# A change to a kernel

A Trainium2 kernel in raw Bass. Each change is traced through the code before it is run; then its result is given, and at the end why.

## The inputs

From the reference program:

~~~python
kernel_name = 'mk_perceiver_d2_seqx_r8_306e96'
~~~

The reference program's inputs, by name, type and shape:

~~~text
x: float32 [64, 32, 256]
ctx_2048: float32 [64, 257, 256]
itok_BxS_0_1023: int32 [64, 32]
mask_Bx1xSxS_fk0: float32 [64, 1, 32, 32]
L0_xattn_Wq: float32 [256, 256]
L0_xattn_Wk: float32 [256, 256]
L0_xattn_Wv: float32 [256, 256]
L0_xattn_Wo: float32 [256, 256]
L0_xattn_gate: float32 [1, 32, 1, 1]
L0_attn_Wq: float32 [256, 256]
L0_attn_bq: float32 [256]
L0_attn_Wk: float32 [256, 256]
L0_attn_bk: float32 [256]
L0_attn_Wv: float32 [256, 256]
L0_attn_bv: float32 [256]
L0_attn_Wo: float32 [256, 256]
L0_attn_bo: float32 [256]
L0_ffn_w1: float32 [1024, 256]
L0_ffn_g1: float32 [256]
L0_ffn_w2: float32 [1024, 256]
L0_ffn_g2: float32 [256]
L0_ffn_w3: float32 [256, 1024]
L0_ffn_g3: float32 [1024]
L1_xattn_W_kvc: float32 [256, 64]
L1_xattn_W_dq: float32 [256, 96]
L1_xattn_W_uq: float32 [96, 2048]
L1_xattn_W_qr: float32 [96, 1024]
L1_xattn_W_uk: float32 [64, 2048]
L1_xattn_W_kr: float32 [64, 64]
L1_xattn_W_uv: float32 [64, 2048]
L1_xattn_W_o: float32 [2048, 256]
L1_attn_Wq: float32 [256, 256]
L1_attn_bq: float32 [256]
L1_attn_Wk: float32 [256, 256]
L1_attn_bk: float32 [256]
L1_attn_Wv: float32 [256, 256]
L1_attn_bv: float32 [256]
L1_attn_Wo: float32 [256, 256]
L1_attn_bo: float32 [256]
L1_attn_truth_gate: float32 [1]
L1_attn_balance_gate: float32 [1]
L1_attn_order_gate: float32 [1]
L1_attn_justice_gate: float32 [1]
L1_attn_harmony_gate: float32 [1]
L1_ffn_router_w: float32 [8, 256]
L1_ffn_gate_w: float32 [8, 512, 256]
L1_ffn_up_w: float32 [8, 512, 256]
L1_ffn_down_w: float32 [8, 256, 512]
~~~

## The kernel

This version passes the check below. Parts that the changes do not touch are left out, as marked.

~~~python
from contextlib import ExitStack
import numpy as np
import concourse.bass as bass
from concourse import mybir
F32 = mybir.dt.float32
BF16 = mybir.dt.bfloat16
I32 = mybir.dt.int32
ALU = mybir.AluOpType
ACT = mybir.ActivationFunctionType
AX = mybir.AxisListType
P = 128
HID = 256
KT = HID // P
B = 64
S = 32
NT = B * S // P
BT = P // S
LC = 257
# ... lines 19 to 23 left out
NEG = -1e30
ATANH_HALF = 0.5493061443340549
G0, HA, D0 = 8, 4, 8
FF = 1024
NE, IE = 8, 512
KVC, QC, R = 64, 96, 64
NH1 = 16
G1 = NH1 // HA
LAYERS = 6
class Signal:
    def __init__(self, sem, per, base=0):
        self.sem, self.per, self.base = sem, per, base
    def at(self, turn, count):
        return turn * self.per + (count + self.base)
class Chain:
    def __init__(self, sem, per):
        self.sem, self.per = sem, per
        self.turn, self.n = 0, 0
    def at(self, turn):
        self.turn, self.n = turn, 0
    def link(self, eng, ins):
        self.n += 1
        ins.then_inc(self.sem, 1)
        eng.wait_ge(self.sem, self.turn * self.per + self.n)
    def end(self):
        assert self.n == self.per, (str(self.sem), self.n, self.per)
def spread(ap, axis, n):
    v = ap.unsqueeze(axis)
    shape = list(v.shape)
    shape[axis] = n
    return v.to_broadcast(shape)
def build(nc, d, out):
    root = ExitStack()
    def signal(name, per=1):
        return Signal(root.enter_context(nc.semaphore(name)), per)
    risen = {}
    def shared(name, per, turns):
        sem, base = risen[name] if name in risen else (root.enter_context(nc.semaphore(name)), 0)
        risen[name] = (sem, base + per * turns)
        return Signal(sem, per, base)
    def chain(name, per):
        return Chain(root.enter_context(nc.semaphore(name)), per)
    def keep(name, shape, dt=F32):
        return root.enter_context(nc.sbuf_tensor(name, shape, dt))
    ps = root.enter_context(nc.psum_tensor("ps", [P, 8, 512], F32))
# ... lines 69 to 74 left out
    ident = keep("ident", [P, P])
# ... lines 76 to 84 left out
    def layer_wait(eng, n, tiles):
        eng.wait_ge(tile_done.sem, tile_done.at(n * NT + tiles, 0))
# ... lines 87 to 106 left out
    def add_to_x(dve, n, t, y):
        x_link.at(n * NT + t)
        x_link.link(dve, dve.tensor_tensor(x_all[:, t, :], y, x_all[:, t, :], ALU.add))
        finish_tile(dve, n + 1, t)
# ... lines 111 to 113 left out
            def sb(name, shape, dt=F32):
                return mem.enter_context(nc.sbuf_tensor(name, shape, dt))
            phases.append(make(sb))
    def adapter_attention(sb):
# ... lines 118 to 139 left out
        cT = [sb(f"a_cT{j}", [P, KT, LC]) for j in range(2)]
# ... lines 141 to 145 left out
        pr = [sb(f"a_pr{j}", [P, G0, LC]) for j in range(2)]
        pT = [sb(f"a_pT{j}", [P, 2, 2, P]) for j in range(2)]
# ... lines 148 to 158 left out
        ot = sb("a_ot", [P, 2, KT, P])
# ... lines 160 to 169 left out
        k_psum, k_out = shared("k_psum", 2, B), signal("a_k_out", 2)
        v_psum, v_out = shared("v_psum", 1, B), shared("v_out", 1, B)
        score_psum, max_ready, self_out = shared("score_psum", 4, B), shared("max_ready", 4, B), signal("a_self_out", 4)
        exp_done, self_sub, self_exp = shared("exp_done", 4, B), shared("both_self_sub_v_psum", 1, B), shared("both_self_exp_v_ready", 1, B)
        sum_link = chain("a_sum_link", 2)
        ratio_ready, scaled, ra_ready = shared("both_ratio_ready_sub_done_r2_done", 1, B), shared("both_scaled_exp_done_z_half", 1, B), shared("both_ra_ready_p_ready_z_ready", 1, B)
# ... lines 176 to 178 left out
        pv_psum, st_done, w_done, o_out = (shared("pv_psum", 4, B), signal("a_st_done"), signal("a_w_done"),
                                           shared("o_out", 1, B))
        ot_ready, y_psum = shared("ot_ready", 1, NT), shared("y_psum", 1, NT)
        QK_BANK = ((1, 2), (3, 4))
        VS_BANK, VT_BANK = (5, 6), 5
        Y_BANK = (1, 3)
        S_BANK, T_BANK, P_BANK, O_BANK = (0, 2), (4, 5), 6, 7
# ... lines 186 to 239 left out
        def scalar(act):
# ... lines 241 to 314 left out
            def stage(t, j, first=False):
                if not first:
                    act.wait_ge(y_psum.sem, y_psum.at(t - 1, 0))
                act.activation(ot[:, j, :, :], oT_all[:, :, tile_cols(t)], ACT.Copy).then_inc(ot_ready.sem, 1)
# ... lines 319 to 323 left out
        def vector(dve):
# ... lines 325 to 398 left out
            def combine(b, j):
                dve.wait_ge(pv_psum.sem, pv_psum.at(b, 4))
                dve.wait_ge(r_out.sem, r_out.at(b, 1))
                dve.tensor_tensor(ow[:, :, :, :].rearrange("p m h q -> p m (h q)"),
                                  ps[:, O_BANK, 0:HID].rearrange("p (m x) -> p m x", m=KT), r4[j][:, :, :], ALU.mult)\
                    .then_inc(w_done.sem, 1)
                dve.wait_ge(w_done.sem, w_done.at(b, 1))
                dve.tensor_reduce(oT_all[:, :, bass.ds(b * S, S)], ow[:, :, :, :].rearrange("p m h q -> p m q h"), AX.X,
                                  ALU.add).then_inc(o_out.sem, 1)
# ... lines 408 to 432 left out
        def tensor(pe):
# ... lines 434 to 486 left out
            def values(b, j):
                pe.wait_ge(k_out.sem, k_out.at(b, 2))
                for c in range(2):
                    for k in range(KT):
                        ins = pe.matmul(ps[:, P_BANK, c * HID:c * HID + HID], lhsT=cT[j][:, k, c * P:c * P + P],
                                        rhs=wvg[:, k, :], start=(k == 0), stop=(k == KT - 1))
                ins.then_inc(v_psum.sem, 1)
# ... lines 494 to 534 left out
            def weigh(b, j, u):
# ... lines 536 to 539 left out
                for c in range(2):
                    for k in range(2):
                        g = 2 * u + k
                        m = g // HA
                        ins = pe.matmul(ps[rows(g), O_BANK, m * P:m * P + P], lhsT=v[j][:, c, g * S:g * S + S],
                                        rhs=pT[u % 2][:, k, c, :], start=(m == 0 and c == 0), stop=(m == 1 and c == 1),
                                        skip_group_check=True)
                ins.then_inc(pv_psum.sem, 1)
            def weigh_shares(b, j, pair):
                pe.wait_ge(st_out.sem, st_out.at(b, 1))
                pe.wait_ge(vb_loaded[j].sem, vb_loaded[j].at(pair + 1, 0))
                for m in range(KT):
                    dst = ps[:, O_BANK, m * P:m * P + P]
                    pe.matmul(dst, lhsT=vbd[j][:, m, :], rhs=pTs[:, m, :], start=False, stop=False, skip_group_check=True)
                    ins = pe.matmul(dst, lhsT=vt[j][:, m * P:m * P + P], rhs=pTt[:, :], start=False, stop=(m == 0),
                                    skip_group_check=True)
# ... lines 556 to 587 left out
            def project(t, j):
                pe.wait_ge(ot_ready.sem, ot_ready.at(t, 1))
                layer_wait(pe, n + 1, t - 1)
                for m in range(KT):
                    ins = pe.matmul(ps[:, Y_BANK[j], 0:HID], lhsT=ot[:, j, m, :], rhs=wo[:, m, :], start=(m == 0),
                                    stop=(m == KT - 1))
                ins.then_inc(y_psum.sem, 1)
# ... lines 595 to 599 left out
    def self_attention(sb):
        n = 1
        NH, DH = 4, 64
# ... lines 603 to 607 left out
        same = sb("b_same", [P, P])
# ... lines 609 to 614 left out
        sm = sb("b_sm", [P, NH])
        ri = sb("b_ri", [P, NH])
        pT = sb("b_pT", [P, NH, P])
        oT = sb("b_oT", [P, KT, P])
        w_loaded = shared("w_loaded", 16 * 6, 1)
        xn_ready, xT_psum, xT_ready = shared("xn_ready", 1, NT), shared("xT_psum", 1, NT), shared("xT_ready", 1, NT)
        qk_psum, qk_ready, v_psum, v_ready = (shared("qk_psum", 1, NT), shared("qk_ready", 4, NT), shared("both_self_sub_v_psum", 1, NT),
                                              shared("both_self_exp_v_ready", 1, NT))
        s_psum, sub_done, exp_done, p_ready = (shared("s_psum", 1, NT), shared("both_ratio_ready_sub_done_r2_done", 1, NT), shared("both_scaled_exp_done_z_half", 1, NT),
                                               shared("both_ra_ready_p_ready_z_ready", 1, NT))
        pT_psum, pT_ready, o_psum, o_ready, y_psum = (shared("pT_psum", 1, NT), shared("pT_ready", 1, NT), shared("o_psum", 1, NT),
                                                      shared("both_st_psum_o_ready_kn_out", 1, NT), shared("y_psum", 1, NT))
        link = chain("b_link", 4)
# ... lines 628 to 633 left out
        def scalar(act):
# ... lines 635 to 646 left out
            def values_out(t):
                act.wait_ge(v_psum.sem, v_psum.at(t, 1))
                act.wait_ge(o_psum.sem, o_psum.at(t, 0))
                act.activation(v[:, :], ps[:, 2, 0:HID], ACT.Copy).then_inc(v_ready.sem, 1)
            def back(t, more=True):
                act.wait_ge(sub_done.sem, sub_done.at(t, 1))
                act.activation(sc[:, :, :], sc[:, :, :], ACT.Exp).then_inc(exp_done.sem, 1)
# ... lines 654 to 668 left out
        def vector(dve):
# ... lines 670 to 674 left out
            def softmax(t, first=False):
# ... lines 676 to 688 left out
                dve.wait_ge(exp_done.sem, exp_done.at(t, 1))
# ... lines 690 to 694 left out
            def add(t):
                dve.wait_ge(y_psum.sem, y_psum.at(t, 1))
# ... lines 697 to 707 left out
        def tensor(pe):
            pe.wait_ge(w_loaded.sem, w_loaded.at(1, 0))
            def front(t):
# ... lines 711 to 725 left out
                pe.matmul(ps[:, 2, 0:HID], lhsT=ones[0:1, :], rhs=bvo[0:1, 0, :], start=False, stop=True)\
                    .then_inc(v_psum.sem, 1)
# ... lines 728 to 734 left out
            def back(t):
# ... lines 736 to 747 left out
                layer_wait(pe, n + 1, t)
                for k in range(KT):
                    pe.matmul(ps[:, 7, 0:HID], lhsT=oT[:, k, :], rhs=wo[:, k, :], start=(k == 0), stop=False)
                pe.matmul(ps[:, 7, 0:HID], lhsT=ones[0:1, :], rhs=bvo[0:1, 1, :], start=False, stop=True)\
                    .then_inc(y_psum.sem, 1)
# ... lines 753 to 759 left out
    def ternary_ffn(sb):
# ... lines 761 to 793 left out
        link, tlink, ylink = chain("c_link", 8), chain("c_tlink", 7), chain("c_ylink", 1)
# ... lines 795 to 798 left out
        nh_ready, nhT_psum, nhT_ready, y_psum = (shared("both_nh_ready_ln_in", 1, NT), shared("both_nhT_psum_ln_done", 1, NT), shared("both_nhT_ready_sc_ready", 1, NT),
# ... lines 800 to 814 left out
        def scalar(act):
# ... lines 816 to 825 left out
            def front(t):
                act.wait_ge(nxT_psum.sem, nxT_psum.at(t, 1))
                act.activation(nxT[:, :, :, :], ps16[:, 0, 0:512].rearrange("p (g k c) -> p g k c", g=2, k=KT),
                               ACT.Copy).then_inc(nxT_ready.sem, 1)
            def back(t, more=True):
# ... lines 831 to 839 left out
                act.wait_ge(y_psum.sem, y_psum.at(t, 0))
# ... lines 841 to 848 left out
        def vector(dve):
# ... lines 850 to 914 left out
            def add(t):
                dve.wait_ge(y_psum.sem, y_psum.at(t, 1))
# ... lines 917 to 932 left out
        def tensor(pe):
# ... lines 934 to 954 left out
            def back(t):
# ... lines 956 to 960 left out
                layer_wait(pe, n + 1, t)
# ... lines 962 to 964 left out
                ins.then_inc(y_psum.sem, 1)
# ... lines 966 to 972 left out
    def latent_attention(sb):
# ... lines 974 to 977 left out
        wuv = sb("d_wuv", [P, NH1, KVC])
# ... lines 979 to 982 left out
        kw = sb("d_kw", [P, KT, P])
        vo = sb("d_vo", [P, 2, HA, HID])
# ... lines 985 to 992 left out
        cT = [sb(f"d_cT{j}", [P, KT, LC]) for j in range(2)]
        own3 = sb("d_own3", [G1, G1])
        ks = sb("d_ks", [P, LC])
        qs = sb("d_qs", [P, BT, HA, S])
        kc = [sb(f"d_kc{j}", [P, LC]) for j in range(2)]
        qc = [sb(f"d_qc{j}", [P, G1, BT, HA, S]) for j in range(2)]
        vc = [sb(f"d_vc{j}", [P, 2, KVC]) for j in range(2)]
        v3 = [sb(f"d_v3{j}", [G1, G1, KVC]) for j in range(2)]
        dist = [sb(f"d_dist{j}", [P, LC]) for j in range(2)]
        wm = sb("d_wm", [P, LC])
        tick = sb("d_tick", [P, 1])
        st = [sb(f"d_st{j}", [P, 2, LC]) for j in range(2)]
        mx = [sb(f"d_mx{j}", [P, 2]) for j in range(2)]
        nm = [sb(f"d_nm{j}", [P, 2]) for j in range(2)]
        pr = [sb(f"d_pr{j}", [P, G1, LC]) for j in range(2)]
        sm = [sb(f"d_sm{j}", [P, G1]) for j in range(2)]
# ... lines 1009 to 1018 stand in the diff
        qc_psum, qc_ready = signal("d_qc_psum"), signal("d_qc_ready")
        seg_link = chain("d_seg_link", 2)
        ctx_loaded = [shared(f"ctx_loaded{j}", 16, B // 2) for j in range(2)]
        k_psum, k_half, k_ready = shared("k_psum", 1, B), signal("d_k_half"), signal("d_k_ready")
        q_psum, q_half, q_ready = signal("d_q_psum"), signal("d_q_half"), signal("d_q_ready")
        v_psum, v_out = shared("v_psum", 1, B), shared("v_out", 1, B)
        score_psum, masked, max_ready, exp_done = (shared("score_psum", 2, B), signal("d_masked", 4),
                                                   shared("max_ready", 2, B), shared("exp_done", 2, B))
        wm_link, dist_ready = chain("d_wm_link", 1), signal("d_dist_ready")
# ... lines 1028 to 1037 stand in the diff
        LOOKBACK = 8
        HALF = R // 2
        ROTARY = ((slice(KVC, KVC + HALF), slice(KVC + HALF, P)), (slice(KVC + HALF, P), slice(KVC, KVC + HALF)))
        def sp(eng):
            for dst, name in ((wdq[:], "d_wdq"), (wuq[:], "d_wuq"), (wuk[:], "d_wuk"), (wuv[:], "d_wuv"),
                              (wo[:], "d_wo"), (wkvcT[:], "d_wkvcT"), (wkr[:], "d_wkr"),
                              (qw[:, :, KVC:P], "d_wqr"), (own3[:], "d_own3"),
                              (kw[:, :, 0:KVC], "d_wkvc"), (krope[:], "d_krope"), (qrope[:], "d_qrope"),
                              (keyno[:], "d_keyno"), (seg[:], "d_seg")):
                eng.dma_start(dst, d[name]).then_inc(w_loaded.sem, 16)
            for j in range(2):
# ... lines 1049 to 1055 stand in the diff
            for b in range(BT):
                step(b, b, 0, (b + 1) // 2)
            with eng.Fori(0, (B - 4 * BT) // (2 * BT)) as i:
                for o in range(2 * BT):
# ... lines 1060 to 1062 left out
        def pool(eng):
            low = slice(KVC, P)
            def key_sum(b, j):
                eng.wait_ge(k_half.sem, k_half.at(b, 1))
                eng.tensor_tensor(kc[j][low, :], kc[j][low, :], ks[low, :], ALU.add).then_inc(k_ready.sem, 1)
            def query_sum(n, s, g):
# ... lines 1069 to 1083 stand in the diff
            act.wait_ge(fold_psum.sem, fold_psum.at(0, 1))
            act.activation(qw[:, :, 0:KVC], ps[0:QC, 0:2, :].rearrange("p a (h c) -> p (a h) c", c=KVC), ACT.Copy)
            act.activation(kw[:, :, KVC:P], ps[:, 2, 0:P].rearrange("p (k r) -> p k r", k=KT), ACT.Copy)
            act.activation(vo[:, :, :, :].rearrange("p a h n -> p (a h n)"),
                           ps[:, 3:7, :].rearrange("p a n -> p (a n)"), ACT.Copy).then_inc(fold_out.sem, 1)
            def input_out(t, j):
                act.wait_ge(xT_psum.sem, xT_psum.at(t, 1))
                act.activation(xnT[:, j, :, :], ps[:, 0, 0:HID].rearrange("p (k c) -> p k c", k=KT), ACT.Copy)\
                    .then_inc(xT_ready.sem, 1)
            def latent_out(t):
                act.wait_ge(qc_psum.sem, qc_psum.at(t, 1))
                act.activation(qcT[:, tile_cols(t)], ps[0:QC, 1, 0:P], ACT.Copy).then_inc(qc_ready.sem, 1)
# ... lines 1096 to 1098 left out
            with act.Fori(0, NT // 2 - 1) as i:
# ... lines 1100 to 1103 left out
            def distances(b, j, first):
                if not first:
                    act.wait_ge(wm_link.sem, b - 1)
                act.activation(dist[j][:, :], keyno[:, :], ACT.Abs, bias=segf[:, bass.ds(b, 1)])\
                    .then_inc(dist_ready.sem, 1)
            def turn_out(b, u, first=False):
                act.wait_ge(t_psum.sem, t_psum.at(b, u + 1))
                if not first:
# ... lines 1112 to 1117 stand in the diff
                    act.wait_ge(max_ready.sem, max_ready.at(b, u + 1))
                    if u == 0 and not first:
                        act.wait_ge(t_psum.sem, t_psum.at(b - 1, 0))
                    for k in range(2):
                        g = 2 * u + k
# ... lines 1123 to 1128 stand in the diff
                    distances(b + 1, 1 - j, isinstance(b, int) and b == 0)
# ... lines 1130 to 1155 stand in the diff
            seg_link.at(0)
            seg_link.link(dve, dve.tensor_copy(segf[:, :], seg[:, :]))
            seg_link.link(dve, dve.tensor_scalar(segf[:, :], segf[:, :], LOOKBACK / 2, -1.0, ALU.subtract, ALU.mult))
            with dve.Fori(0, NT // 2) as i:
# ... lines 1160 to 1162 left out
            def keys_out(b, j, first):
                dve.wait_ge(k_psum.sem, k_psum.at(b, 1))
                if not first:
                    dve.wait_ge(k_ready.sem, k_ready.at(b, 0))
                    dve.wait_ge(score_psum.sem, score_psum.at(b - 1, 0))
                dve.tensor_tensor(kc[j][:, :], ps[:, P_BANK, 0:LC], krope[:, 0, :], ALU.mult)
                for at, to in ROTARY:
                    ins = dve.tensor_tensor(ks[to, :], ps[at, P_BANK, 0:LC], krope[at, 1, :], ALU.mult)
                ins.then_inc(k_half.sem, 1)
            def queries_out(n, s, g, first):
                dve.wait_ge(q_psum.sem, q_psum.at(n, 1))
                if not first:
                    dve.wait_ge(q_ready.sem, q_ready.at(n, 0))
                src = ps[:, P_BANK, :].rearrange("p (e b q) -> p b e q", e=HA, b=BT)
                dve.tensor_tensor(qc[s][:, g, :, :, :], src, spread(spread(qrope[:, 0, :], 1, BT), 2, HA), ALU.mult)
                for at, to in ROTARY:
                    ins = dve.tensor_tensor(qs[to, :, :, :], src[at], spread(spread(qrope[at, 1, :], 1, BT), 2, HA),
                                            ALU.mult)
                ins.then_inc(q_half.sem, 1)
            def values_out(b, j, first):
                dve.wait_ge(v_psum.sem, v_psum.at(b, 1))
                if not first:
                    dve.wait_ge(pv_psum.sem, pv_psum.at(b - 1, 0))
                dve.tensor_copy(vc[j][:, :, :], ps[:, T_BANK[1], P:2 * P].rearrange("p (c e) -> p c e", c=2))
                dve.tensor_tensor(v3[j][:, :, :], spread(ps[0:G1, T_BANK[1], 2 * P:2 * P + KVC], 1, G1),
                                  spread(own3[:, :], 2, KVC), ALU.mult).then_inc(v_out.sem, 1)
            def last_out(b, first=False):
                dve.wait_ge(t3_psum.sem, t3_psum.at(b, 1))
# ... lines 1191 to 1205 stand in the diff
                    dve.wait_ge(exp_done.sem, exp_done.at(b - 1, u + 1))
                dve.memset(tick[:, :], 0.0)
                for k in range(2):
                    dve.tensor_tensor_reduce(out=st[u][:, k, :], in0=ps[:, S_BANK[u] + k, 0:LC], in1=wm[:, :],
                                             scale=SCALE, scalar=NEG, op0=ALU.add, op1=ALU.max,
# ... lines 1211 to 1218 left out
                wm_link.link(dve, dve.tensor_scalar(wm[:, :], dist[j][:, :], LOOKBACK / 2, NEG, ALU.is_gt,
                                                    ALU.mult))
            def step(b, s, tile, pair):
                j, n = s % 2, b if isinstance(b, int) else BT
# ... lines 1223 to 1235 stand in the diff
                    if n >= BT - 1:
                        dve.wait_ge(score_psum.sem, score_psum.at(b + 1 - (s + 1) % BT, 0))
                    queries_out(b + AHEAD, (s + AHEAD) // BT % 2, (s + 1) % BT, False)
            keys_out(0, 0, True)
# ... lines 1240 to 1253 stand in the diff
                pe.matmul(ps[0:QC, h // 8, (h % 8) * KVC:(h % 8) * KVC + KVC], lhsT=wuq[:, h, :], rhs=wuk[:, h, :],
                          start=True, stop=True)
            for k in range(KT):
                pe.matmul(ps[:, 2, k * R:k * R + R], lhsT=wkvcT[:, k * P:k * P + P], rhs=wkr[:, :],
                          start=True, stop=True)
            for h in range(NH1):
                g, e = h // HA, h % HA
                a = (g // 2) * HA + e
                ins = pe.matmul(ps[64 * (g % 2):64 * (g % 2) + 64, 3 + a // 2, (a % 2) * HID:(a % 2) * HID + HID],
                                lhsT=wuv[:, h, :], rhs=wo[:, h, :], start=True, stop=True)
            ins.then_inc(fold_psum.sem, 1)
            pe.wait_ge(fold_out.sem, fold_out.at(0, 1))
            def turn_x(t, j):
                pe.wait_ge(xn_ready.sem, xn_ready.at(t, 1))
                pe.wait_ge(xT_ready.sem, xT_ready.at(t, 0))
                for k in range(KT):
                    ins = pe.transpose(ps[:, 0, k * P:k * P + P], xn[:, j, k * P:k * P + P], ident[:, :])
# ... lines 1271 to 1287 left out
            def keys(b, j, pair, first=False):
                pe.wait_ge(ctx_loaded[j].sem, ctx_loaded[j].at(pair + 1, 0))
                if isinstance(b, int) and b > B - BT:
                    pe.wait_ge(q_half.sem, q_half.at(B, 0))
                    pe.wait_ge(k_half.sem, k_half.at(b, 0))
                elif not first:
                    pe.wait_ge(q_half.sem, q_half.at(b + BT, 0))
                for k in range(KT):
                    ins = pe.matmul(ps[:, P_BANK, 0:LC], lhsT=kw[:, k, :], rhs=cT[j][:, k, :], start=(k == 0),
                                    stop=(k == KT - 1))
                ins.then_inc(k_psum.sem, 1)
            def queries(n, g, tile, b):
                pe.wait_ge(k_half.sem, k_half.at(b, 1))
                if isinstance(n, int) and 0 < n < AHEAD:
                    pe.wait_ge(q_half.sem, q_half.at(n, 0))
                for e in range(HA):
# ... lines 1304 to 1322 stand in the diff
                        ins = pe.transpose(ps[:, T_BANK[0], (2 * k + c) * P:(2 * k + c + 1) * P],
# ... lines 1324 to 1329 stand in the diff
                if u == 0:
                    pe.wait_ge(k_ready.sem, k_ready.at(b, 1))
                    pe.wait_ge(q_ready.sem, q_ready.at(b - s % BT + BT, 0))
                if not first:
                    pe.wait_ge(masked.sem, masked.at(b - 1, 2 * u + 2))
                for k in range(2):
                    g = 2 * u + k
                    ins = pe.matmul(ps[:, S_BANK[u] + k, 0:LC],
                                    lhsT=qc[s // BT][:, g, s % BT, :, :].rearrange("p h q -> p (h q)"),
                                    rhs=kc[j][:, :], start=True, stop=True)
                ins.then_inc(score_psum.sem, 1)
            def weigh(b, j, u):
                if u == 0:
# ... lines 1343 to 1368 stand in the diff
                if n < B - AHEAD:
# ... lines 1370 to 1375 stand in the diff
                queries(piece, piece % BT, piece // BT, 0)
            steps(pe, step)
            weigh(B - 2, 0, 1)
            turn(B - 1, 1, 0)
            turn_last(B - 1, 1, B - 1)
# ... lines 1381 to 1413 stand in the diff
        n = 4
        D = 16
        NH = NH1
# ... lines 1417 to 1448 left out
        pr = sb("e_pr", [P, NH, S])
        pT = sb("e_pT", [P, HA, P])
        ow = sb("e_ow", [P, HID])
        oT = sb("e_oT", [P, KT, P])
# ... lines 1453 to 1461 left out
        glink, link = chain("e_glink", 3), chain("e_link", 12)
        xn_ready, xT_psum, xT_ready = shared("xn_ready", 1, NT), shared("xT_psum", 1, NT), shared("xT_ready", 1, NT)
        qk_psum, qk_ready = shared("qk_psum", 1, NT), shared("qk_ready", 3 * KT, NT)
        v_psum, v_ready, vb_loaded = shared("v_psum", 1, NT), shared("v_out", 1, NT), [shared(f"vb_loaded{j}", 16 * 4 * BT, NT // 2) for j in range(2)]
# ... lines 1466 to 1468 left out
        t_done, exp_in, exp_done = (shared("both_up_psum_t_done", 1, NT), shared("both_sil_done_exp_in", 2, NT),
# ... lines 1470 to 1476 left out
        oT_psum, oT_ready, y_psum = shared("oT_psum", 1, NT), shared("oT_ready", 1, NT), shared("y_psum", 1, NT)
        xb_done = shared("both_h3_ready_xb_done", 1, NT)
        (MAX, MEAN, SE, SU, RSE, LSE, AD, TMAX, T1, T2, CON, LOW) = range(12)
        S_BANK, X_BANK, QK_BANK, V_BANK, PT_BANK, O_BANK, Y_BANK = 0, 2, 3, 4, 5, 6, 7
# ... lines 1481 to 1483 left out
        def sp(eng):
            for dst, name in ((wqk, "e_wqk"), (wv, "e_wv"), (wo, "e_wo"), (bqk, "e_bqk"), (bvT, "e_bvT"), (bo, "e_bo"),
                              (head, "e_head"), (odd, "e_odd"), (bonus, "e_bonus"), (gates, "e_gates")):
                eng.dma_start(dst[:], d[name]).then_inc(w_loaded.sem, 16)
# ... lines 1488 to 1520 left out
        def scalar(act):
# ... lines 1522 to 1526 left out
            def turned(t):
                act.wait_ge(xT_psum.sem, xT_psum.at(t, 1))
                act.activation(xnT[:, :, :], ps[:, X_BANK, 0:HID].rearrange("p (k c) -> p k c", k=KT), ACT.Copy)\
                    .then_inc(xT_ready.sem, 1)
            def queries_keys(t):
                act.wait_ge(qk_psum.sem, qk_psum.at(t, 1))
                for m in range(KT):
                    act.activation(q[:, m, :], ps[:, QK_BANK, m * P:m * P + P], ACT.Identity, bias=bq[:, m:m + 1],
                                   scale=1.0 / np.sqrt(D)).then_inc(qk_ready.sem, 1)
                for m in range(KT):
                    for o in range(2):
                        act.activation(kx[:, m, o, :], ps[:, QK_BANK, HID + m * P:HID + m * P + P], ACT.Identity,
                                       bias=bk[:, m, o:o + 1], scale=odd[:, o:o + 1]).then_inc(qk_ready.sem, 1)
            def values(t, j, pair=0):
                act.wait_ge(v_psum.sem, v_psum.at(t, 1))
                if pair is not None:
                    act.wait_ge(vb_loaded[j].sem, vb_loaded[j].at(pair, 0))
                act.activation(vs[j][:, :, :, 0:D], ps[:, V_BANK, 0:HID].rearrange("p (h g e) -> p h g e", h=BT, g=HA),
                               ACT.Copy).then_inc(v_ready.sem, 1)
            def scores(t, first=False):
# ... lines 1547 to 1550 left out
                act.activation(sc[:, :, :].rearrange("p (j n) k -> p j (n k)", j=2), ps[:, S_BANK:S_BANK + 2, 0:HID], ACT.Copy).then_inc(sc_ready.sem, 1)
# ... lines 1552 to 1554 left out
                act.activation(kn2[:, :], ps[:, V_BANK, KN_AT:KN_AT + NH], ACT.Copy).then_inc(kn_out.sem, 1)
# ... lines 1556 to 1559 left out
            def outputs(t):
                act.wait_ge(oT_psum.sem, oT_psum.at(t, 1))
                act.activation(oT[:, :, :], ps[:, Y_BANK, HID:2 * HID].rearrange("p (k c) -> p k c", k=KT), ACT.Copy)\
                    .then_inc(oT_ready.sem, 1)
            def step(t, j, pair, prev=True, more=True):
# ... lines 1565 to 1569 left out
                act.activation(w2[:, :, :], w1[:, :, :], ACT.Exp).then_inc(exp_done.sem, 1)
# ... lines 1571 to 1578 left out
                act.activation(pr[:, :, :], f[:, :, :], ACT.Exp).then_inc(exp_done.sem, 1)
# ... lines 1580 to 1592 left out
        def vector(dve):
# ... lines 1594 to 1612 left out
            dve.tensor_copy(yb[:, :], ps[:, Y_BANK, 0:HID]).then_inc(yb_ready.sem, 1)
            def scaled(t):
                dve.wait_ge(o_psum.sem, o_psum.at(t, 1))
                o = ps[:, O_BANK, 0:NH * DV].rearrange("p (n e) -> p n e", e=DV)
                dve.reciprocal(r2[:, :], o[:, :, D]).then_inc(r2_done.sem, 1)
# ... lines 1618 to 1620 left out
            def added(t):
                dve.wait_ge(y_psum.sem, y_psum.at(t, 1))
                dve.wait_ge(xb_done.sem, xb_done.at(t, 1))
                add_to_x(dve, n, t, ps[:, Y_BANK, 0:HID])
            def step(t, prev=True, more=True, more2=True):
# ... lines 1626 to 1630 left out
                dve.tensor_tensor(w1[:, :, :], sc[:, :, :], spread(rc[:, MAX, :], 2, S), ALU.subtract).then_inc(exp_in.sem, 1)
# ... lines 1632 to 1638 left out
                dve.wait_ge(exp_done.sem, exp_done.at(t, 1))
# ... lines 1640 to 1664 left out
                dve.tensor_tensor(f[:, :, :], tt[:, :, :], spread(rc[:, LOW, :], 2, S), ALU.add).then_inc(exp_in.sem, 1)
# ... lines 1666 to 1675 left out
        def tensor(pe):
# ... lines 1677 to 1686 left out
            def project(t):
                pe.wait_ge(xT_ready.sem, xT_ready.at(t, 1))
                for w in range(2):
                    for m in range(KT):
                        for k in range(KT):
                            at = (w * KT + m) * P
                            ins = pe.matmul(ps[:, QK_BANK, at:at + P], lhsT=wqk[:, w, k, m * P:m * P + P],
                                            rhs=xnT[:, k, :], start=(k == 0), stop=(k == KT - 1))
                ins.then_inc(qk_psum.sem, 1)
            def project_v(t, first=False):
# ... lines 1697 to 1703 left out
                ins.then_inc(v_psum.sem, 1)
# ... lines 1705 to 1724 left out
            def turn_p(t):
                pe.wait_ge(exp_done.sem, exp_done.at(t, 2))
# ... lines 1727 to 1739 left out
            def turn_o(t):
                pe.wait_ge(o_ready.sem, o_ready.at(t, 1))
                layer_wait(pe, n + 1, t)
                for k in range(KT):
                    ins = pe.transpose(ps[:, Y_BANK, HID + k * P:HID + k * P + P], ow[:, k * P:k * P + P], ident[:, :])
                ins.then_inc(oT_psum.sem, 1)
            def output(t):
                pe.wait_ge(oT_ready.sem, oT_ready.at(t, 1))
                for k in range(KT):
                    ins = pe.matmul(ps[:, Y_BANK, 0:HID], lhsT=oT[:, k, :], rhs=wo[:, k, :], start=(k == 0),
                                    stop=(k == KT - 1))
                ins.then_inc(y_psum.sem, 1)
# ... lines 1752 to 1787 left out
    def experts(sb):
# ... lines 1789 to 1826 left out
        link = chain("f_link", 19)
# ... lines 1828 to 1832 left out
        nh_done, hT_psum, hT_ready, y_psum, y_out = (signal("f_nh_done", NE), signal("f_hT_psum", NE),
# ... lines 1834 to 1868 left out
        def scalar(act):
# ... lines 1870 to 1876 left out
            def turned(t, s):
                act.wait_ge(xT_psum.sem, xT_psum.at(t, 1))
                act.activation(xnT[:, :, :], ps[:, 0, 0:HID].rearrange("p (k c) -> p k c", k=KT), ACT.Copy)\
                    .then_inc(xT_ready.sem, 1)
# ... lines 1881 to 1887 left out
            def step(t, s, more, first=False):
                for e in range(NE if more else NE + LAG):
# ... lines 1890 to 1903 left out
                    if k < NE and not (first and k < 0):
                        act.wait_ge(size_done.sem, size_done.at(t, k + 1))
                        act.activation(act_[k % 2][:, :], act_[k % 2][:, :], ACT.Identity, bias=magic[:, 0:1],
                                       scale=ams[k % 4][:, 3:4]).then_inc(q_done.sem, 1)
# ... lines 1908 to 1914 left out
        def vector(dve):
# ... lines 1916 to 1925 left out
            AHEAD = 3
# ... lines 1927 to 1980 left out
            def step(t, s, more, first=False):
                elink.at(t)
                def output(k):
                    if first and k < 0:
                        return
                    dve.wait_ge(y_psum.sem, y_psum.at(t, k + 1))
                    dve.wait_ge(y_out.sem, y_out.at(t, k))
                    x = x_all[:, t if k >= 0 else t - 1, :]
                    dve.scalar_tensor_tensor(x, ps[:, 7, 0:HID], ams[k % 4][:, 4:5], x, ALU.mult, ALU.add)\
                        .then_inc(y_out.sem, 1)
                    if k == -1:
                        dve.wait_ge(y_out.sem, y_out.at(t, 0))
                        finish_tile(dve, n + 1, t - 1)
# ... lines 1994 to 2035 left out
        def tensor(pe):
# ... lines 2037 to 2045 left out
            def turned(t, s):
                pe.wait_ge(xn_ready.sem, xn_ready.at(t, 1))
                for k in range(KT):
                    ins = pe.transpose(ps[:, 0, k * P:k * P + P], xn[:, k * P:k * P + P], ident[:, :])
                ins.then_inc(xT_psum.sem, 1)
# ... lines 2051 to 2105 left out
        sp.dma_start(ident[:, :], d["ident"]).then_inc(const_loaded.sem, 16)
# ... lines 2107 to 2194 left out
    at = np.arange(HID).reshape(KT, BT, 2, 16)
# ... lines 2196 to 2222 left out
~~~

## The check

Each version is built for the chip and then run in the instruction-level simulator with its race detector on. The run must end, and the outputs must be finite and agree with the reference within bounds. A version can fail by a data race, a semaphore race, a deadlock, NaN or inf, wrong values, a read of memory that it has not written, or a refusal by the build. The simulator fills memory that was never written with NaN and refuses most reads of bytes that still belong to an earlier tile.

## Change 1, to the kernel above

~~~diff
--- before.py
+++ after.py
@@ -1009,10 +1009,7 @@
         ri = [sb(f"d_ri{j}", [P, G1]) for j in range(2)]
         pT = [sb(f"d_pT{j}", [P, 2, 2, P]) for j in range(2)]
         pT3 = sb("d_pT3", [G1, P])
-        o_all = sb("d_o", [P, B, G1 * KVC])
-        ot = sb("d_ot", [P, 2, BT, G1 * KVC])
-        oT = [sb("d_oT", [P, 2, HA, P])[:, :, :, :],
-              wuv[:, :, :].rearrange("p n c -> p (n c)").rearrange("p (a h q) -> p a h q", a=2, h=HA)]
+        ot = [sb(f"d_ot{j}", [P, 2 * HA, BT, S]) for j in range(2)]
         w_loaded = shared("w_loaded", 16 * 14, 1)
         fold_psum, fold_out = signal("d_fold_psum"), signal("d_fold_out")
         xn_ready, xT_psum, xT_ready = shared("xn_ready", 1, NT), shared("xT_psum", 1, NT), shared("xT_ready", 1, NT)
@@ -1028,10 +1025,9 @@
         t_psum, t_out, pv_psum, o_out = (shared("t_psum", 2, B), shared("t_out", 2, B), shared("pv_psum", 2, B),
                                          shared("o_out", 1, B))
         t3_psum, t3_out = signal("d_t3_psum"), signal("d_t3_out")
-        r_link = chain("d_r_link", 1)
-        ot_ready, oT_psum, oT_ready, y_psum = (shared("ot_ready", 1, NT), shared("oT_psum", 1, NT), shared("oT_ready", 2, NT),
-                                               shared("y_psum", 1, NT))
-        TURN_BANK, Y_BANK = (0, 2), (4, 5)
+        ri_ready, scaled = signal("d_ri_ready", 2), shared("both_scaled_exp_done_z_half", 2, B)
+        y_psum = shared("y_psum", 1, NT)
+        Y_AT = HID
         S_BANK, T_BANK, O_BANK, P_BANK = (0, 2), (4, 5), 6, 7
         LAST = 2 * P
         SCALE = float(1.0 / np.sqrt(P + R).astype(np.float32))
@@ -1049,7 +1045,7 @@
                 eng.dma_start(cT[j][:, :, :], d["ctx"][j]).then_inc(ctx_loaded[j].sem, 16)
             with eng.Fori(1, B // 2) as i:
                 for j in range(2):
-                    eng.wait_ge(v_psum.sem, v_psum.at(i * 2 + (j - 1), 0))
+                    eng.wait_ge(k_psum.sem, k_psum.at(i * 2 + (j - 1), 0))
                     eng.dma_start(cT[j][:, :, :], d["ctx"][i * 2 + j]).then_inc(ctx_loaded[j].sem, 16)
         AHEAD = BT + 1
         def steps(eng, step):
@@ -1069,15 +1065,30 @@
                 eng.wait_ge(q_half.sem, q_half.at(n, 1))
                 eng.tensor_tensor(qc[s][low, g, :, :, :], qc[s][low, g, :, :, :], qs[low, :, :, :], ALU.add)\
                     .then_inc(q_ready.sem, 1)
+            def scale(b, j, u):
+                eng.wait_ge(ri_ready.sem, ri_ready.at(b, u + 1))
+                groups = slice(2 * u, 2 * u + 2)
+                eng.tensor_tensor(pr[j][:, groups, :], pr[j][:, groups, :], spread(ri[j][:, groups], 2, LC), ALU.mult)\
+                    .then_inc(scaled.sem, 1)
             def step(b, s, tile, pair):
-                if not (isinstance(b, int) and b == B - 1):
+                last = isinstance(b, int)
+                if not (last and b == 0):
+                    if not (last and b - 1 >= B - AHEAD):
+                        eng.wait_ge(q_ready.sem, q_ready.at(b - 1 + AHEAD, 1))
+                    scale(b - 1, (s + 1) % 2, 1)
+                    eng.wait_ge(scaled.sem, scaled.at(b - 1, 2))
+                if not (last and b == B - 1):
                     key_sum(b + 1, (s + 1) % 2)
+                    eng.wait_ge(k_ready.sem, k_ready.at(b + 1, 1))
+                scale(b, s % 2, 0)
+                eng.wait_ge(scaled.sem, scaled.at(b, 1))
                 if not (isinstance(b, int) and b >= B - AHEAD):
                     query_sum(b + AHEAD, (s + AHEAD) // BT % 2, (s + 1) % BT)
             key_sum(0, 0)
             for piece in range(AHEAD):
                 query_sum(piece, piece // BT, piece % BT)
             steps(eng, step)
+            scale(B - 1, 1, 1)
         def scalar(act):
             act.wait_ge(w_loaded.sem, w_loaded.at(1, 0))
             norm_scalar(act, n)
@@ -1112,6 +1123,12 @@
                     act.wait_ge(pv_psum.sem, pv_psum.at(b - 1, u + 1))
                 act.activation(pT[u][:, :, :, :], ps[:, T_BANK[0], :].rearrange("p (g c q) -> p g c q", g=2, c=2),
                                ACT.Copy).then_inc(t_out.sem, 1)
+            def output_out(b, s, tile):
+                act.wait_ge(pv_psum.sem, pv_psum.at(b, 2))
+                if s % BT == 0 and not (isinstance(tile, int) and tile < 2):
+                    act.wait_ge(y_psum.sem, y_psum.at(tile - 1, 0))
+                act.activation(ot[s // BT][:, :, s % BT, :], ps[:, O_BANK, 0:HID].rearrange("p (n q) -> p n q", q=S),
+                               ACT.Copy).then_inc(o_out.sem, 1)
             def step(b, s, tile, pair):
                 j, first = s % 2, isinstance(b, int) and b < 2
                 for u in range(2):
@@ -1123,6 +1140,8 @@
                         ins = act.activation(pr[j][:, g, :], st[u][:, k, :], ACT.Exp, bias=nm[u][:, k:k + 1],
                                              accum_out=sm[j][:, g:g + 1])
                     ins.then_inc(exp_done.sem, 1)
+                    if u == 0 and not first:
+                        output_out(b - 2, (s - 2) % 8, tile - (1 if s % BT < 2 else 0))
                     if not (isinstance(b, int) and b == 0):
                         turn_out(b - 1, u, first)
                 if not (isinstance(b, int) and b == B - 1):
@@ -1130,26 +1149,10 @@
             act.wait_ge(seg_link.sem, 2)
             distances(0, 0, True)
             steps(act, step)
+            output_out(B - 2, 6, NT - 1)
             for u in range(2):
                 turn_out(B - 1, u)
-            act.wait_ge(o_out.sem, o_out.at(B, 0))
-            def stage(t, j):
-                act.activation(ot[:, j, :, :], o_all[:, bass.ds(t * BT, BT), :], ACT.Copy).then_inc(ot_ready.sem, 1)
-            def turned(t, j):
-                act.wait_ge(oT_psum.sem, oT_psum.at(t, 1))
-                banks = ps[:, TURN_BANK[j]:TURN_BANK[j] + 2, :]
-                for a in range(2):
-                    act.activation(oT[j][:, a, :, :].rearrange("p h (b q) -> p b h q", b=BT),
-                                   banks.rearrange("p x (y a h q) -> p (x y) a h q", y=2, a=2, h=HA)[:, :, a, :, :],
-                                   ACT.Copy).then_inc(oT_ready.sem, 1)
-            for j in range(2):
-                stage(j, j)
-            with act.Fori(0, NT // 2 - 1) as i:
-                for j in range(2):
-                    turned(i * 2 + j, j)
-                    stage(i * 2 + (j + 2), j)
-            for j in range(2):
-                turned(NT - 2 + j, j)
+            output_out(B - 1, 7, NT - 1)
         def vector(dve):
             dve.wait_ge(w_loaded.sem, w_loaded.at(1, 0))
             norm_vector(dve, n)
@@ -1191,15 +1194,13 @@
                 if not first:
                     dve.wait_ge(pv_psum.sem, pv_psum.at(b - 1, 1))
                 dve.tensor_copy(pT3[:, :], ps[0:G1, T_BANK[1], 0:P]).then_inc(t3_out.sem, 1)
-            def recip(b, j):
-                dve.wait_ge(exp_done.sem, exp_done.at(b, 2))
-                r_link.at(b)
-                r_link.link(dve, dve.reciprocal(ri[j][:, :], sm[j][:, :]))
-            def combine(b, j):
-                dve.wait_ge(pv_psum.sem, pv_psum.at(b, 2))
-                dve.tensor_tensor(o_all[:, b, :].rearrange("p (g c) -> p g c", g=G1),
-                                  ps[:, O_BANK, 0:HID].rearrange("p (g c) -> p g c", g=G1),
-                                  spread(ri[j][:, :], 2, KVC), ALU.mult).then_inc(o_out.sem, 1)
+            def recip(b, j, u):
+                dve.wait_ge(exp_done.sem, exp_done.at(b, u + 1))
+                groups = slice(2 * u, 2 * u + 2)
+                dve.reciprocal(ri[j][:, groups], sm[j][:, groups]).then_inc(ri_ready.sem, 1)
+            def output(t):
+                dve.wait_ge(y_psum.sem, y_psum.at(t, 1))
+                add_to_x(dve, n, t, ps[:, O_BANK, Y_AT:Y_AT + HID])
             def scores_out(b, u, first):
                 dve.wait_ge(score_psum.sem, score_psum.at(b, u + 1))
                 if not first:
@@ -1223,13 +1224,14 @@
                 window(b, j, n == 0)
                 scores_out(b, 0, n == 0)
                 if n > 0:
-                    recip(b - 1, 1 - j)
-                if n > 1:
-                    combine(b - 2, j)
+                    recip(b - 1, 1 - j, 1)
                 values_out(b, j, n < 2)
                 if n < B - 1:
                     keys_out(b + 1, 1 - j, n == 0)
+                recip(b, j, 0)
                 scores_out(b, 1, n == 0)
+                if s % BT == 1 and n > 1:
+                    output(tile - 1)
                 if n > 0:
                     last_out(b - 1, n == 1)
                 if n < B - AHEAD:
@@ -1240,14 +1242,9 @@
             for piece in range(AHEAD):
                 queries_out(piece, piece // BT, piece % BT, piece == 0)
             steps(dve, step)
-            recip(B - 1, 1)
-            combine(B - 2, 0)
+            recip(B - 1, 1, 1)
             last_out(B - 1)
-            combine(B - 1, 1)
-            with dve.Fori(0, NT // 2) as i:
-                for j in range(2):
-                    dve.wait_ge(y_psum.sem, y_psum.at(i * 2 + j, 1))
-                    add_to_x(dve, n, i * 2 + j, ps[:, Y_BANK[j], 0:HID])
+            output(NT - 1)
         def tensor(pe):
             pe.wait_ge(w_loaded.sem, w_loaded.at(1, 0))
             for h in range(NH1):
@@ -1304,19 +1301,19 @@
                     ins = pe.matmul(ps[:, P_BANK, e * P:e * P + P], lhsT=qw[:, g * HA + e, :], rhs=qcT[:, tile_cols(tile)],
                                     start=True, stop=True)
                 ins.then_inc(q_psum.sem, 1)
-            def values(b, j, first):
+            def values_wait(b, first):
                 if not first:
                     pe.wait_ge(t3_out.sem, t3_out.at(b - 1, 0))
+                pe.wait_ge(k_half.sem, k_half.at(b, 1))
+            def values(b, j):
                 for c in range(2):
-                    for k in range(KT):
-                        pe.matmul(ps[:, T_BANK[1], P + c * KVC:P + c * KVC + KVC], lhsT=cT[j][:, k, c * P:c * P + P],
-                                  rhs=kw[:, k, 0:KVC], start=(k == 0), stop=(k == KT - 1))
-                for k in range(KT):
-                    ins = pe.matmul(ps[0:G1, T_BANK[1], 2 * P:2 * P + KVC], lhsT=cT[j][:, k, LAST:LC].to_broadcast([P, G1]),
-                                    rhs=kw[:, k, 0:KVC], start=(k == 0), stop=(k == KT - 1))
+                    pe.transpose(ps[:, T_BANK[1], P + c * KVC:P + c * KVC + KVC], kc[j][0:KVC, c * P:c * P + P],
+                                 ident[0:KVC, 0:KVC])
+                ins = pe.matmul(ps[0:G1, T_BANK[1], 2 * P:2 * P + KVC], lhsT=kc[j][0:KVC, LAST:LC].to_broadcast([KVC, G1]),
+                                rhs=ident[0:KVC, 0:KVC], start=True, stop=True)
                 ins.then_inc(v_psum.sem, 1)
             def turn(b, j, u):
-                pe.wait_ge(exp_done.sem, exp_done.at(b, 2))
+                pe.wait_ge(scaled.sem, scaled.at(b, u + 1))
                 pe.wait_ge(t_out.sem, t_out.at(b, u))
                 for k in range(2):
                     for c in range(2):
@@ -1324,6 +1321,7 @@
                                            pr[j][:, 2 * u + k, c * P:c * P + P], ident[:, :])
                 ins.then_inc(t_psum.sem, 1)
             def turn_last(b, j, values):
+                pe.wait_ge(scaled.sem, scaled.at(b, 2))
                 pe.wait_ge(v_out.sem, v_out.at(values, 1))
                 pe.transpose(ps[0:G1, T_BANK[1], 0:P], pr[j][:, :, LAST], ident[:, :]).then_inc(t3_psum.sem, 1)
             def score(b, j, u, s, first):
@@ -1343,26 +1341,35 @@
                     pe.wait_ge(t3_out.sem, t3_out.at(b, 1))
                     pe.wait_ge(v_out.sem, v_out.at(b, 1))
                     pe.wait_ge(o_out.sem, o_out.at(b, 0))
-                    pe.matmul(ps[:, O_BANK, 0:HID], lhsT=pT3[:, :], rhs=v3[j][:, :, :].rearrange("p g c -> p (g c)"),
-                              start=True, stop=False)
+                    for k in range(2):
+                        pe.matmul(ps[:, O_BANK, k * P:k * P + P], lhsT=v3[j][:, 2 * k:2 * k + 2, :].rearrange("p g c -> p (g c)"),
+                                  rhs=pT3[:, :], start=(k == 0), stop=False, skip_group_check=True)
                 pe.wait_ge(t_out.sem, t_out.at(b, u + 1))
-                for k in range(2):
-                    g = 2 * u + k
-                    dst = ps[:, O_BANK, g * KVC:g * KVC + KVC]
-                    pe.matmul(dst, lhsT=pT[u][:, k, 0, :], rhs=vc[j][:, 0, :], start=False, stop=False)
-                    ins = pe.matmul(dst, lhsT=pT[u][:, k, 1, :], rhs=vc[j][:, 1, :], start=False,
-                                    stop=(g == G1 - 1))
+                for c in range(2):
+                    for k in range(2):
+                        ins = pe.matmul(ps[KVC * k:KVC * k + KVC, O_BANK, u * P:u * P + P], lhsT=vc[j][:, c, :],
+                                        rhs=pT[u][:, k, c, :], start=False, stop=(u == 1 and c == 1),
+                                        skip_group_check=True)
                 ins.then_inc(pv_psum.sem, 1)
+            def project(t, a, b):
+                pe.wait_ge(o_out.sem, o_out.at(b, 0))
+                for h in range(2 * HA):
+                    ins = pe.matmul(ps[:, O_BANK, Y_AT:Y_AT + HID], lhsT=ot[a][:, h, :, :].rearrange("p b q -> p (b q)"),
+                                    rhs=vo[:, h // HA, h % HA, :], start=(h == 0), stop=(h == 2 * HA - 1))
+                ins.then_inc(y_psum.sem, 1)
             def step(b, s, tile, pair):
                 j, n = s % 2, b if isinstance(b, int) else BT
                 score(b, j, 0, s, n == 0)
                 if n > 1:
                     weigh(b - 2, j, 1)
-                values(b, j, n == 0)
+                values_wait(b, n == 0)
                 if n > 0:
                     turn(b - 1, 1 - j, 0)
+                values(b, j)
                 if n < B - 1:
                     keys(b + 1, 1 - j, pair)
+                if s % BT == 1 and n > 1:
+                    project(tile - 1, (s - BT) % 8 // BT, b - 1)
                 score(b, j, 1, s, n == 0)
                 if n > 0:
                     turn_last(b - 1, 1 - j, b)
@@ -1370,6 +1377,8 @@
                     queries(b + AHEAD, (s + 1) % BT, tile + (2 if s % BT == BT - 1 else 1), b + 1)
                 if n > 0:
                     turn(b - 1, 1 - j, 1)
+                    if s % BT == 1 and n > 1:
+                        layer_wait(pe, 4, tile)
                     weigh(b - 1, 1 - j, 0)
             keys(0, 0, 0, first=True)
             for piece in range(AHEAD):
@@ -1381,33 +1390,7 @@
             weigh(B - 1, 1, 0)
             turn(B - 1, 1, 1)
             weigh(B - 1, 1, 1)
-            def turn_o(t, j, first=False):
-                pe.wait_ge(ot_ready.sem, ot_ready.at(t, 1))
-                if not first:
-                    pe.wait_ge(oT_ready.sem, oT_ready.at(t - 1, 0))
-                for b in range(BT):
-                    for a in range(2):
-                        at = (b % 2) * HID + a * P
-                        ins = pe.transpose(ps[:, TURN_BANK[j] + b // 2, at:at + P], ot[:, j, b, a * P:a * P + P],
-                                           ident[:, :])
-                ins.then_inc(oT_psum.sem, 1)
-            def project(t, j, first=False):
-                pe.wait_ge(oT_ready.sem, oT_ready.at(t, 2))
-                if not first:
-                    layer_wait(pe, n + 1, t - 1)
-                for a in range(2):
-                    for h in range(HA):
-                        ins = pe.matmul(ps[:, Y_BANK[j], 0:HID], lhsT=oT[j][:, a, h, :], rhs=vo[:, a, h, :],
-                                        start=(a == 0 and h == 0), stop=(a == 1 and h == HA - 1))
-                ins.then_inc(y_psum.sem, 1)
-            for j in range(2):
-                turn_o(j, j, first=True)
-            project(0, 0, first=True)
-            with pe.Fori(0, NT // 2 - 1) as i:
-                for j in range(2):
-                    turn_o(i * 2 + (j + 2), j)
-                    project(i * 2 + (j + 1), 1 - j)
-            project(NT - 1, 1)
+            project(NT - 1, 1, B)
         return dict(sp=sp, pool=pool, scalar=scalar, vector=vector, tensor=tensor)
     phase(latent_attention)
     def gated_attention(sb):
~~~

### Trace

1. The hunks in order.
 - Buffers: `o_all`, the old `ot` and `oT` go. `ot` becomes two `[P, 8, 4, 32]` tiles, so space shrinks.
 - Semaphores: `r_link`, `ot_ready`, `oT_psum`, `oT_ready` go. `ri_ready` (2 a turn) and `scaled` (shared, 2·B) arrive. Y moves to bank 6, columns 256:512.
 - sp: the cT reload waits on `k_psum`.
 - pool: new `scale` multiplies `pr` by `ri` in place, with own-engine waits around it.
 - scalar: `output_out` copies bank 6 to `ot`; the closing loops go.
 - vector: `recip` is per half, `combine` goes, `output(t)` runs inside the steps.
 - tensor: `values` transposes `kc`, `turn` and `turn_last` wait on `scaled`, `weigh` produces the transposed output, and `project` and `layer_wait(pe, 4, tile)` are added.

2. cT reload. Context i*2+j goes to `cT[j]`, last used by b = i*2+j-2. `k_psum.at(i*2+(j-1), 0)` needs i*2+j-1 key groups, which includes that b. The only remaining cT reader is `keys`, so the weaker wait covers all readers.

3. Are the `kc` rows for `values` written? `keys_out` writes `kc[j][:, :]`, then the two `ks` halves, whose last one raises `k_half`. `values_wait` has `k_half.at(b, 1)`. Pool afterwards writes only `kc[j][low]`, partitions 64 to 127; `values` reads 0:64. The next writer of `kc[j]`, `keys_out(b+2)`, waits `score_psum.at(b+1, 0)`, and `score(b, 1)` follows `values(b)` on TensorE, whose matmuls complete in program order. The overwrite is closed.

4. Are those values right? The old product was cT with `kw[:, k, 0:KVC]`; `kc[0:64]` is the same product times `krope[0:64, 0]`. `ROTARY` touches only rows 64 and up, so a factor of one is natural on the content rows. The filling of `d_krope` is left out. Legality: transpose input `[64, 128]` with `ident[0:64, 0:64]` gives `[128, 64]`; the last column gives `[4, 64]`. All are fp32 in bank 5.

5. `scale`. For b: exp(b, u) raises `exp_done` 2b+u+1, `recip(b, j, u)` waits for it and raises `ri_ready`, pool waits for it, and `turn` waits `scaled.at(b, u+1)`. `turn_last` reads all four groups after `scaled.at(b, 2)`. Reuse of `pr[j]` and `sm[j]` at b+2: scalar waits `t_psum.at(b+1, 0)`, meaning both turns of b, which followed both scalings and the earlier `turn_last(b)`. `ri[j]` is rewritten only after `exp_done(b+2, ...)`, hence after both scalings. Pool has SBUF operands only, and the broadcast `[P, 2, 257]` fits.

6. Can pool hang on its own waits? Step 0: `key_sum(1)`, k_ready 2, `scale(0, 0)`, `query_sum(5)`. Step 1 waits q_ready 6, which pieces 0 to 5 supply. Step 59 waits for piece 63, issued at step 58; step 60 skips by `b - 1 >= B - AHEAD` (59 ≥ 59). The tail `scale(B-1, 1, 1)` brings `scaled` to 128 = 2·64, matching the shared base.

7. Cross-engine cycle at middle step b.
 - Vector: `scores_out(b,0)`, `recip(b-1,1)`, `values_out(b)`, `keys_out(b+1)`, `recip(b,0)`, `scores_out(b,1)`, `output`, `last_out(b-1)`, `queries_out(b+5)`.
 - TensorE's `turn(b-1, 0)` needs `scale(b-1, 0)` from pool step b-1, which needs `recip(b-1, 0)` and `keys_out(b)` of vector step b-1; neither needs TensorE step b.
 - `turn_last(b-1)` needs `scale(b-1, 1)`, first in pool step b, fed by the early `recip(b-1, 1)`.
 - `recip(b, 0)` needs exp(b, 0), which needs only `max_ready` and older turns.
 - `project` needs `output_out(b-2)`, after exp(b, 0) on scalar and after `weigh(b-2, 1)`, earlier in the same TensorE step.
 - Pool's `query_sum(b+5)` needs the last vector item, which waits on nothing later of pool. No cycle forms.

8. Bank 6 traffic. `weigh(b-1, ..., 0)` waits `o_out.at(b-1, 0)`, so `output_out(b-2)` has finished reading. `project` at s%4==1 waits `o_out.at(b-1, 0)` too: at b=5 that is 4 outputs, b = 0..3, exactly tile 0. Vector then reads columns 256:512; does the next `weigh` write beside it? `layer_wait(pe, 4, tile)` sits before it, and at b=5 needs 64+1, which only `finish_tile` after that read gives. Scalar's next read, `output_out(b-1)`, needs `pv_psum` after this wait. So TensorE, ScalarE and VectorE never meet in that bank.

9. `has_written` bits. The first matmul of `weigh` has start for k==0 and clears the bank over all quadrants; k==1 with start False finds clear bits and overwrites. The PSUM page of the Trainium skill describes this idiom for disjoint columns. Later matmuls at rows 64k, columns u*P have their bits set and add. `project` starts its own group only after the weigh group is complete, and its clearing hurts nothing still accumulating. The stop flags reach both row halves.

10. Layout. `v3[:, 2k:2k+2]` gives rows (g%2, c) at column block g//2; `weigh` writes g=2u+k to rows 64k, block u: the same. Columns within a block are (h, q), so `"p (n q)"` gives n = (g//2)*4+h. `project` uses `vo[:, h // HA, h % HA]`, and the fold puts head g, e at a=(g//2)*4+e, partitions 64*(g%2). Output rows (b q) are the token order. The reciprocal was folded in before the transposition, so each query row is scaled once.

11. `ot` slots. At step 6 `output_out(4, 4, tile 1)` fills `ot[1]`. At step 10 b=8 refills `ot[0]` and waits `y_psum.at(1, 0)`, which `project(0)` at step 5 supplies. At b=4, tile-1=0 for item 2, correct; at s=1, `(1-4)%8//4` = 1 picks `ot[1]` for an odd tile. Totals: 62 outputs in steps plus 2 = 64 for `o_out`; 15 projections plus 1 = 16 for `y_psum`.

12. Tail. Scalar does `output_out(62)`, both turns, `output_out(63)`. TensorE does `weigh(62,1)`, `turn(63,0)`, `turn_last`, `weigh(63,0)` with o_out 63, `turn(63,1)`, `weigh(63,1)`, then `project(15, 1, B)` with o_out 64. Vector supplies `recip(63,1)`, then `last_out(63)`. Each wait has an earlier supplier.

13. Early writes to `x_all`. All tiles pass the input section before the steps, and `output` waits on a TensorE group after it, so the norm readers of x are done. The body of `finish_tile` is left out.

14. Weighing. No printed line yields a fault. The riskiest access is vector's read of Y in bank 6 beside the next `weigh`, closed by `layer_wait(pe, 4, tile)`. The remaining doubt is the unseen content rows of `krope` and the unseen `finish_tile`. The forecast is a pass.

Verdict before the run: it passes the check (chance of passing: 83 in 100).

### Result

The version passed the check. It also gave the right result on a Trainium2 chip.

## Why change 1 passed

A near version failed with a data race:

~~~text
RaceCondition: Serialization hazard (Pool instruction with Q7 core 0 reading SBUF partitions 64-79 then Pool instruction with Q7 core 4 reading SBUF partitions 64-79): the earlier instruction is Pool instruction #304 and engine Pool is only synchronized with Pool instructions through #302 when the current instruction issues; two Q7 cores both reading, or both writing, the same 16 SBUF partitions at the same time can corrupt data and hang the Pool engine (seen on trn2 hardware). Make the Pool engine wait for the earlier instruction's completion before it issues the current one.
Earlier instruction:
[cut]
~~~

From that version to this one:

~~~diff
--- before.py
+++ after.py
@@ -1072,9 +1072,15 @@
                     .then_inc(scaled.sem, 1)
             def step(b, s, tile, pair):
-                if not (isinstance(b, int) and b == 0):
+                last = isinstance(b, int)
+                if not (last and b == 0):
+                    if not (last and b - 1 >= B - AHEAD):
+                        eng.wait_ge(q_ready.sem, q_ready.at(b - 1 + AHEAD, 1))
                     scale(b - 1, (s + 1) % 2, 1)
-                if not (isinstance(b, int) and b == B - 1):
+                    eng.wait_ge(scaled.sem, scaled.at(b - 1, 2))
+                if not (last and b == B - 1):
                     key_sum(b + 1, (s + 1) % 2)
+                    eng.wait_ge(k_ready.sem, k_ready.at(b + 1, 1))
                 scale(b, s % 2, 0)
+                eng.wait_ge(scaled.sem, scaled.at(b, 1))
                 if not (isinstance(b, int) and b >= B - AHEAD):
                     query_sum(b + AHEAD, (s + AHEAD) // BT % 2, (s + 1) % BT)
~~~

The easiest place to break is Pool's order. `key_sum` and `query_sum` work on `low = slice(KVC, P)`, so they start at partition 64. The new `scale` works on all 128 partitions, from 0. Counted from the start partition, partitions 64-79 belong to core 0 in the sums and to core 4 in `scale`. Consecutive Pool instructions are no barrier between cores, says the Trainium skill's GPSIMD page. The message adds the deciding rule: two cores both reading, or both writing, the same 16 partitions is a hazard, even on different tiles.

The near version lacked the four own-engine waits. Its message names core 0, then core 4, so a sum followed by a `scale`. The likely pairs are `key_sum(b + 1, ...)` then `scale(b, s % 2, 0)`, or the previous step's `query_sum` then `scale(b - 1, ..., 1)`. Vector's `ri_ready` does not show that the preceding sum has finished.

Here each change of start has its wait: `q_ready.at(b - 1 + AHEAD, 1)` before the first `scale`, `scaled.at(b - 1, 2)` before `key_sum`, `k_ready.at(b + 1, 1)` before the second `scale`, and `scaled.at(b, 1)` before `query_sum`. From step 60 on the `q_ready` wait is skipped, because step 59 issued no `query_sum`. Before the change, this phase's printed Pool work all started at 64.

The trace in hindsight. The data and slot checks of steps 5, 8 and 11 hold on a recount: `scaled` reaches 128, `o_out` gets 62 + 2 and `y_psum` 15 + 1. Step 6 is where the real risk lay, but it asked only whether Pool's own waits could hang. It never asked what they protect, so the core overlap between start 64 and start 0 was left unexamined. Step 4 took the content rows of `d_krope` to be one, a guess on unprinted lines, and step 13 rested on the unprinted body of `finish_tile`. The matching outputs and the race-free run settle both doubts for this test, and the chip run gave the right result too.

To carry over. When a Pool instruction with a different start partition joins others on that engine, map the partitions to Q7 cores for each neighbouring pair and find a completion wait at every change of start, even where the tiles differ.
